# A change to a kernel

A Trainium2 kernel in raw Bass. Each change is traced through the code before it is run; then its result is given, and at the end why.

## The inputs

From the reference program:

~~~python
kernel_name = 'mk_audio_tower_d1_tok_audfeat512_r4_70044e'
~~~

The reference program's inputs, by name, type and shape:

~~~text
x: float32 [32, 750, 8]
L0_tok_W: float32 [128, 128]
L0_tok_b: float32 [128]
L0_attn_ln_g: float32 [1]
L0_attn_uv_w: float32 [640, 128]
L0_attn_uv_b: float32 [640]
L0_attn_gamma: float32 [2, 128]
L0_attn_beta: float32 [2, 128]
L0_attn_w_bias: float32 [255]
L0_attn_o_w: float32 [128, 256]
L0_attn_o_b: float32 [128]
L0_ffn_weight: float32 [128, 128]
~~~

## The kernel

This version passes the check below. Lines that stand in the diff are not repeated here, as marked.

~~~python
import numpy as np
import concourse.bass as bass
import concourse.mybir as mybir
# ... lines 4 to 9 stand in the diff
AX = mybir.AxisListType.X
SEQS, FRAMES, CHANNELS = 32, 750, 8
PATCH, STRIDE = 16, 8
S = (FRAMES - PATCH) // STRIDE + 1
D = 128
E = 256
GB = 4
G = SEQS // GB
T = GB * S
TILE = (0, 128, T - 128)
NT = len(TILE)
REPEAT = 2 * 128 - TILE[2]
EPS = 1e-5
FP8_MAX = 448.0
EXPONENT_BITS = 0x7F800000
LEAST_EXPONENT = 2.0 ** -6
ROUNDER = 1.5 * 2.0 ** 20
(C_BU0, C_BU1, C_BBASE, C_GQ, C_GK, C_BQ, C_BK, C_GQS, C_GKS, C_BQS, C_BKS, C_LNG) = range(12)
NCOL = 12
R_B, R_OB, R_VB, NROW = 0, D, 2 * D, 2 * D + E
K_ID, K_COS, K_SIN, NCONST = 0, D, D + S, D + 2 * S
def build(nc, patches, tok_w, uv_t, o_t, ffn_w, cols, rows, bias_t, consts, out):
    ctx = ExitStack()
    with ctx:
        def sb(name, shape, dt=F32):
            return ctx.enter_context(nc.sbuf_tensor(name, shape, dt))
        def sem(name):
# ... lines 37 to 42 stand in the diff
        con = sb("con", [128, NCONST])
        biasT = sb("biasT", [S, S])
        rowf = sb("rowf", [3, NROW])
        rowr = sb("rowr", [3, NROW])
        rowp = sb("rowp", [3, 3, NROW], BF16)
        rowa = sb("rowa", [3, NROW], BF16)
        rowb = sb("rowb", [3, NROW], BF16)
        row3 = sb("row3", [3, NROW], BF16)
        ones3 = sb("ones3", [3, 128], BF16)
# ... lines 52 to 64 stand in the diff
        psin = [sb(f"psin{p}", [D, T]) for p in (0, 1)]
        qT = [sb(f"qT{p}", [D, T]) for p in (0, 1)]
        kT = [sb(f"kT{p}", [D, T]) for p in (0, 1)]
        uT = [sb(f"uT{p}", [128, 2, T]) for p in (0, 1)]
        vv = [sb(f"vv{p}", [S, GB, E]) for p in (0, 1)]
# ... lines 70 to 75 stand in the diff
        mv1, mv2 = sb("mv1", [128, NT, 2]), sb("mv2", [128, NT, 2])
        guard = sb("guard", [128, NT])
        powin1, powin2 = sb("powin1", [128, 2 * NT]), sb("powin2", [128, NT])
        rr1, rr2 = sb("rr1", [128, 2 * NT]), sb("rr2", [128, NT])
        nmr2 = sb("nmr2", [128, NT])
        ra1 = sb("ra1", [128, NT])
        nmra = sb("nmra", [128, NT])
        rxg = sb("rxg", [128, NT])
        nmrx = sb("nmrx", [128, NT])
        h2 = sb("h2", [128, G * NT * D])
        yT = sb("yT", [D, G * T])
        amax = sb("amax", [128, G])
        wmag = sb("wmag", [128, 8])
        xmag = sb("xmag", [128, 8])
# ... lines 90 to 108 stand in the diff
        res_ready, xn_ready, xnT_ready, relu_ready, silu_done, yT_ready, xs_ready, z_ready = (
            sem(n) for n in ("res_ready", "xn_ready", "xnT_ready", "relu_ready", "silu_done", "yT_ready", "xs_ready",
                             "z_ready"))
# ... lines 112 to 122 stand in the diff
        class Group:
            def __init__(self, half, c):
                self.half, self.c = half, c
                self.par = c % 2
                self.n = 2 * half + c
                self.pair = half + c // 2
            def __add__(self, d):
                return Group(self.half, self.c + d)
            def there(self):
                return not isinstance(self.n, int) or 0 <= self.n < G
        def wait(eng, s, value):
            if not isinstance(value, int) or value > 0:
                eng.wait_ge(s, value)
        def wait_apart(eng, s, value, passed, count):
            eng.wait_ge(passed, count)
            wait(eng, s, value)
        FIRST, LOOP_FROM, LOOP_TO, LAST = -3, 1, 5, G
        def steps(eng, step):
            for k in range(FIRST, LOOP_FROM):
                step(Group(0, k))
            with eng.Fori(0, (LOOP_TO - LOOP_FROM) // 2) as i:
                step(Group(i, LOOP_FROM))
# ... lines 145 to 156 stand in the diff
            return ap.rearrange("p (b s) -> p b s", b=GB)
        def every_seq(ap, n=128):
            return ap.unsqueeze(1).to_broadcast([n, GB, S])
        @block.sync
        def _(sp):
# ... lines 162 to 171 stand in the diff
                if g.there() and g.c >= 2:
                    wait(sp, h_ready, g.n - 1)
                    load_x(g)
                g = k + 1
                if g.there():
                    wait(sp, silu_done, 5 * g.n + 1)
                    for lo, hi in ((0, 64), (64, 0)):
                        sp.dma_start(bswp[g.par][lo:lo + 64, :], base[g.par][hi:hi + 64, :]).then_inc(swapped[g.par], 16)
            steps(sp, step)
            with sp.Fori(0, G) as g:
                wait_apart(sp, out_ready, g + 1, tokw_in, 16)
                rows_of = h2[:, bass.ts(g, NT * D)].rearrange("p (j d) -> p j d", j=NT)
                to = out[bass.ts(g, T), :]
                sp.dma_start(to[0:256, :].rearrange("(j p) d -> p j d", p=128), rows_of[:, 0:2, :]).then_inc(out_done, 16)
                sp.dma_start(to[256:T, :], rows_of[REPEAT:128, 2, :]).then_inc(out_done, 16)
            sp.wait_ge(out_done, 32 * G)
        @block.tensor
        def _(pe):
            mm = nc.tensor.matmul
# ... lines 191 to 225 stand in the diff
                    if g.c == 0:
# ... lines 227 to 243 stand in the diff
                                      per_batch(kern[g.par], b), start=True, stop=True)
                        last.then_inc(kv_ready, 1)
# ... lines 246 to 254 stand in the diff
                        pe.wait_ge(con_in, 16)
                    wait(pe, xn_ready, g.n + 1)
                    for j, t0 in enumerate(TILE):
                        last = nc.tensor.transpose(tr_ps[:, t0:t0 + 128], xn[g.par][:, j, :], ident)
                    last.then_inc(xt_ready, 1)
                g = k
# ... lines 261 to 302 stand in the diff
            def step(k):
                g = k + 1
                if g.there():
                    if g.c == 0:
# ... lines 307 to 337 stand in the diff
                             bias=col[:, C_BU0 + c:C_BU0 + c + 1])
# ... lines 339 to 345 stand in the diff
                    run(yT[:, bass.ts(g.n, T)], tr_ps[:, 0:T], ACT.Copy).then_inc(yT_ready, 1)
# ... lines 347 to 378 stand in the diff
                if g.there():
                    wait(pool, silu_done, 5 * g.n + 1)
# ... lines 381 to 396 stand in the diff
                    nc.gpsimd.tensor_tensor(by_seq(psin[g.par][:, :]), by_seq(bswp[g.par][:, :]),
                                            every_seq(con[:, K_SIN:K_SIN + S]), ALU.mult).then_inc(p_ready, 1)
                g = k + -1
                if g.there():
                    wait_apart(pool, offset2_ready, g.n + 1, con_in, 16)
                    for j in range(NT):
                        last = nc.gpsimd.tensor_scalar(yn[g.par][:, j, :], hcur[g.par][:, j * D:(j + 1) * D],
                                                       rr2[:, j:j + 1], nmr2[:, j:j + 1], ALU.mult, ALU.add)
                    last.then_inc(yn_ready, 1)
                g = k + 3
                if g.there():
# ... lines 408 to 421 stand in the diff
            done = [0]
            def link(ins):
                done[0] += 1
                ins.then_inc(setup, 1)
                dve.wait_ge(setup, done[0])
            v.memset(ones3[:, :], 1.0).then_inc(ones_ready, 1)
            dve.wait_ge(row_in, 16)
            link(v.tensor_copy(rowp[:, 0, :], rowf[:, :]))
            link(v.tensor_tensor(rowr[:, :], rowf[:, :], rowp[:, 0, :], ALU.subtract))
            link(v.tensor_copy(rowp[:, 1, :], rowr[:, :]))
            link(v.tensor_tensor(rowp[:, 2, :], rowr[:, :], rowp[:, 1, :], ALU.subtract))
            dve.wait_ge(con_in, 16)
            link(v.tensor_scalar(rowa[:, :], rowp[:, 0, :], con[0:3, 0:1], None, ALU.mult))
# ... lines 435 to 452 stand in the diff
                dve.wait_ge(wmax_all, 1)
# ... lines 454 to 470 stand in the diff
                    if g.c == 0:
                        dve.wait_ge(col_in, 16)
                    wait(dve, pow1_ready, g.n + 1)
                    v.tensor_scalar(rxg[:, :], rr1[:, NT:], col[:, C_LNG:C_LNG + 1], None, ALU.mult).then_inc(gain_ready, 1)
                    v.tensor_scalar(ra1[:, :], rr1[:, 0:NT], 1.0, None, ALU.add)
# ... lines 476 to 488 stand in the diff
                    last.then_inc(raw2, 1)
                    v.tensor_copy(h2[:, bass.ts(g.n, NT * D)], hcur[g.par][:, :]).then_inc(h2_kept, 1)
                    wait_apart(dve, raw2, g.n + 1, con_in, 16)
                    for j in range(NT):
                        last = v.bn_aggr(mv2[:, j, :], bn2[:, j, :])
# ... lines 494 to 516 stand in the diff
                        last = v.bn_aggr(mv1[:, j, :], bn1[:, j, :])
                    last.then_inc(mean1, 1)
                    wait(dve, mean1, g.n + 1)
                    v.tensor_scalar(guard[:, :], mv1[:, :, 1], EPS * EPS, EPS * EPS * EPS,
                                    ALU.mult, ALU.add).then_inc(guard1, 1)
# ... lines 522 to 527 stand in the diff
                    for c in range(2):
                        wait(dve, kv_ready, 2 * g.n + c + 1)
                        v.scalar_tensor_tensor(prod[g.par][:, c, :], kv_ps[c][:, 0:T], 1.0 / D, uT[g.par][:, c, :],
                                               ALU.mult, ALU.mult).then_inc(prod_ready, 1)
                g = k + 1
                if g.there():
                    wait(dve, p_ready, g.n + 1)
                    wait(dve, half_ready, g.n + 1)
                    for to, gs in ((qT, C_GQS), (kT, C_GKS)):
# ... lines 537 to 569 stand in the diff
    angle = (np.arange(S, dtype=np.float32)[None, :] * frequency[:, None]).astype(np.float64)
    cos, sin = np.cos(angle).astype(np.float32), np.sin(angle).astype(np.float32)
    return np.concatenate([np.eye(128, dtype=np.float32), np.concatenate([cos, cos]),
                           np.concatenate([-sin, sin])], axis=1)
def kernel(x, L0_tok_W, L0_tok_b, L0_attn_ln_g, L0_attn_uv_w, L0_attn_uv_b, L0_attn_gamma, L0_attn_beta,
           L0_attn_w_bias, L0_attn_o_w, L0_attn_o_b, L0_ffn_weight):
    import concourse.bacc as bacc
    from concourse.bass_utils import run_bass_kernel_spmd
    a = [np.asarray(t) for t in (x, L0_tok_b, L0_attn_ln_g, L0_attn_uv_w, L0_attn_uv_b, L0_attn_gamma,
                                 L0_attn_beta, L0_attn_w_bias, L0_attn_o_w, L0_attn_o_b)]
    x, tok_b, ln_g, uv_w, uv_b, gamma, beta, w_bias, o_w, o_b = a
    token = np.arange(S)[:, None] * STRIDE * CHANNELS + np.arange(PATCH * CHANNELS)[None, :]
    patches = x.reshape(SEQS, FRAMES * CHANNELS)[:, token]
    swap = np.roll(np.arange(D), D // 2)
    vectors = [uv_b[0:128], uv_b[128:256], uv_b[2 * E:], gamma[0], gamma[1], beta[0], beta[1],
               gamma[0][swap], gamma[1][swap], beta[0][swap], beta[1][swap], np.repeat(ln_g, D)]
    row = np.concatenate([tok_b, o_b, uv_b[E:2 * E]])
    toeplitz = np.arange(S)[:, None] - np.arange(S)[None, :] + (S - 1)
    arrays = {
        "patches": patches.transpose(2, 0, 1).reshape(D, SEQS * S),
        "tok_w": np.asarray(L0_tok_W),
        "uv_t": uv_w.T,
        "o_t": o_w.T,
        "ffn_w": np.asarray(L0_ffn_weight),
        "cols": np.stack(vectors, axis=1),
        "rows": np.stack([row, row, row]),
        "bias_t": w_bias[toeplitz],
        "consts": shape_constants(),
    }
    arrays = {k: np.ascontiguousarray(t) for k, t in arrays.items()}
    nc = bacc.Bacc("TRN2", target_bir_lowering=False, num_devices=1)
    args = [nc.dram_tensor(k, t.shape, F32, kind="ExternalInput").ap() for k, t in arrays.items()]
    out = nc.dram_tensor("out", (SEQS * S, D), F32, kind="ExternalOutput").ap()
    build(nc, *args, out)
    r = run_bass_kernel_spmd(nc, [arrays], core_ids=[0])
    return r.results[0]["out"].reshape(SEQS, S, D)
~~~

## The check

Each version is built for the chip and then run in the instruction-level simulator with its race detector on. The run must end, and the outputs must be finite and agree with the reference within bounds. A version can fail by a data race, a semaphore race, a deadlock, NaN or inf, wrong values, a read of memory that it has not written, or a refusal by the build. The simulator fills memory that was never written with NaN and refuses most reads of bytes that still belong to an earlier tile.

## Change 1, to the kernel above

~~~diff
--- before.py
+++ after.py
@@ -4,6 +4,7 @@
 from concourse.alu_op_type import AluOpType as ALU
 from contextlib import ExitStack
 F32 = mybir.dt.float32
+F32R = mybir.dt.float32r
 BF16 = mybir.dt.bfloat16
 I32 = mybir.dt.int32
 ACT = mybir.ActivationFunctionType
@@ -37,6 +38,7 @@
             return ctx.enter_context(nc.semaphore(name))
         wtok = sb("wtok", [D, D])
         wuv = sb("wuv", [D, 2 * E + D])
+        wuvh, wuvl = sb("wuvh", [D, 2 * E + D], F32R), sb("wuvl", [D, 2 * E + D], F32R)
         wo = sb("wo", [128, 2, D])
         wffn = sb("wffn", [D, D])
         col = sb("col", [128, NCOL])
@@ -52,13 +54,12 @@
         tq = sb("tq", [128, S])
         tk = sb("tk", [128, S])
         expo = sb("expo", [128, 2 * NT])
-        identb = sb("identb", [S, S], BF16)
-        bias3 = sb("bias3", [S, 3, S], BF16)
-        biasr = sb("biasr", [S, S])
+        warm = sb("warm", [128, 2])
         ident = con[:, K_ID:K_ID + 128]
         xT = [sb(f"xT{p}", [D, T]) for p in (0, 1)]
         xn = [sb(f"xn{p}", [128, NT, D]) for p in (0, 1)]
-        xnT = [sb(f"xnT{p}", [D, T]) for p in (0, 1)]
+        xnTh = [sb(f"xnTh{p}", [D, T], F32R) for p in (0, 1)]
+        xnTl = [sb(f"xnTl{p}", [D, T], F32R) for p in (0, 1)]
         base = [sb(f"base{p}", [D, T]) for p in (0, 1)]
         bswp = [sb(f"bswp{p}", [D, T]) for p in (0, 1)]
         pcos = [sb(f"pcos{p}", [D, T]) for p in (0, 1)]
@@ -70,6 +71,7 @@
         kern = [sb(f"kern{p}", [S, T]) for p in (0, 1)]
         prod = [sb(f"prod{p}", [128, 2, T]) for p in (0, 1)]
         yn = [sb(f"yn{p}", [128, NT, D]) for p in (0, 1)]
+        ssum = sb("ssum", [S, T])
         relu = sb("relu", [S, T])
         hcur = [sb(f"hcur{p}", [128, NT * D]) for p in (0, 1)]
         bn1, bn2 = sb("bn1", [128, NT, 6]), sb("bn2", [128, NT, 6])
@@ -90,19 +92,21 @@
         wexp = sb("wexp", [128, D], I32)
         wrnd = sb("wrnd", [128, 3, D])
         wq = sb("wq", [128, D], BF16)
-        expn = sb("expn", [128, T], I32)
-        magic = sb("magic", [128, T])
-        summed = sb("summed", [128, T])
-        yq = [sb(f"yq{p}", [128, T], BF16) for p in (0, 1)]
+        expn = sb("expn", [128, 2 * T], I32)
+        magic = sb("magic", [128, 2 * T])
+        summed = sb("summed", [128, 2 * T])
+        yq = [sb(f"yq{p}", [128, 2 * T], BF16) for p in (0, 1)]
         zz = [sb(f"zz{p}", [128, NT * D]) for p in (0, 1)]
         bank = [ctx.enter_context(nc.psum_tensor(f"bank{i}", [128, 512], F32)) for i in range(8)]
-        h_ps, tr_ps, ring, s_ps, kv_ps, o_ps = bank[0], bank[1], bank[2:4], bank[4], bank[5:7], bank[7]
+        h_ps, tr_ps, ring, kv_ps, so_ps = (bank[0], bank[4]), bank[1], bank[2:4], bank[5:7], bank[7]
+        ffn_ps = [ring, kv_ps]
         x_in = [sem(f"x_in{p}") for p in (0, 1)]
         tokw_in, uv_in, misc_in = sem("tokw_in"), sem("uv_in"), sem("misc_in")
         row_in, col_in, con_in, bias_in, ffnw_in = (sem(n) for n in ("row_in", "col_in", "con_in", "bias_in", "ffnw_in"))
         swapped = [sem(f"swapped{p}") for p in (0, 1)]
         setup, rows_ready, ropes_ready, wq_ready = sem("setup"), sem("rows_ready"), sem("ropes_ready"), sem("wq_ready")
         expo_ready, ones_ready = sem("expo_ready"), sem("ones_ready")
+        warm_ready, wuvh_ready, wuvl_ready = sem("warm_ready"), sem("wuvh_ready"), sem("wuvl_ready")
         wmax_part, wmax_all, xmax_part, xmax_all = (sem(n) for n in ("wmax_part", "wmax_all", "xmax_part", "xmax_all"))
         h_ready, xt_ready, ring_ready, qk_ready, kv_ready, o_ready, yt_ready, ffn_ready = (
             sem(n) for n in ("h_ready", "xt_ready", "ring_ready", "qk_ready", "kv_ready", "o_ready", "yt_ready", "ffn_ready"))
@@ -112,11 +116,12 @@
         cos_ready, p_ready, pow1_ready, pow2_ready, kern_ready, yn_ready, out_ready = (
             sem(n) for n in ("cos_ready", "p_ready", "pow1_ready", "pow2_ready", "kern_ready", "yn_ready", "out_ready"))
         (raw1, mean1, guard1, powin1_ready, gain_ready, scale_ready, raw2, mean2, powin2_ready, offset2_ready,
-         prod_ready, half_ready, rope_ready, h2_ready, h2_kept, q_exp, q_magic, q_sum, yq_ready, scales_ready,
-         bias_ready) = (
+         prod_ready, half_ready, rope_ready, h2_ready, h2_kept, sum_ready, low_ready, q_exp, q_magic, q_sum, yq_ready, scales_ready,
+         out_scale_ready) = (
             sem(n) for n in ("raw1", "mean1", "guard1", "powin1_ready", "gain_ready", "scale_ready", "raw2", "mean2",
                              "powin2_ready", "offset2_ready", "prod_ready", "half_ready", "rope_ready", "h2_ready",
-                             "h2_kept", "q_exp", "q_magic", "q_sum", "yq_ready", "scales_ready", "bias_ready"))
+                             "h2_kept", "sum_ready", "low_ready", "q_exp", "q_magic", "q_sum", "yq_ready",
+                             "scales_ready", "out_scale_ready"))
         amax_ready = sem("amax_ready")
         out_done = sem("out_done")
         block = ctx.enter_context(nc.Block())
@@ -145,12 +150,6 @@
                 step(Group(i, LOOP_FROM + 1))
             for k in range(LOOP_TO, LAST + 1):
                 step(Group(0, k))
-        def pairs(eng, one):
-            one(Group(0, 0))
-            one(Group(0, 1))
-            with eng.Fori(0, G // 2 - 1) as i:
-                one(Group(i, 2))
-                one(Group(i, 3))
         def per_batch(ap, b):
             return ap[:, b * S:(b + 1) * S]
         def by_seq(ap):
@@ -162,10 +161,9 @@
             def load_x(g):
                 sp.dma_start(xT[g.par][:, :], patches[:, bass.ts(g.n, T)]).then_inc(x_in[g.par], 16)
             load_x(Group(0, 0))
-            sp.dma_start(rowf[:, :], rows).then_inc(row_in, 16)
+            sp.dma_start(wuv[:, :], uv_t).then_inc(uv_in, 16)
+            load_x(Group(0, 1))
             sp.dma_start(con[:, :], consts).then_inc(con_in, 16)
-            load_x(Group(0, 1))
-            sp.dma_start(wuv[:, :], uv_t).then_inc(uv_in, 16)
             sp.dma_start(wo[:, :, :], o_t.rearrange("(c p) d -> p c d", p=128)).then_inc(misc_in, 16)
             def step(k):
                 g = k + 3
@@ -191,35 +189,29 @@
             def ring_use(g, j):
                 wait(pe, silu_done, 5 * g.n + j - 1)
                 return ring[(g.c + j) % 2]
+            def split_product(to, w, x, first, last):
+                mm(to, w[0], x[0], start=first, stop=False)
+                mm(to, w[1], x[0], start=False, stop=False)
+                return mm(to, w[0], x[1], start=False, stop=last)
+            def project_features(g, j, lo):
+                ps = ring_use(g, j)
+                w = wuvh[:, lo:lo + 128], wuvl[:, lo:lo + 128]
+                split_product(ps[:, 0:T], w, (xnTh[g.par][:, :], xnTl[g.par][:, :]), True, True).then_inc(ring_ready, 1)
             def step(k):
                 g = k + 1
                 if g.there():
-                    wait(pe, xnT_ready, g.n + 1)
                     if g.c == 0:
-                        pe.wait_ge(uv_in, 16)
-                    ps = ring_use(g, 0)
-                    mm(ps[:, 0:T], wuv[:, 2 * E:], xnT[g.par][:, :], start=True, stop=True).then_inc(ring_ready, 1)
+                        pe.wait_ge(wuvl_ready, 1)
+                    wait(pe, low_ready, g.n + 1)
+                    project_features(g, 0, 2 * E)
                 g = k
                 if g.there():
-                    if g.c == 0:
-                        pe.wait_ge(bias_ready, 1)
-                    wait(pe, relu_ready, g.n)
-                    for part in range(3):
-                        mm(s_ps[0:S, 0:T], identb[:, :], every_seq(bias3[:, part, :], S), start=(part == 0), stop=False)
+                    wait(pe, h2_ready, g.n)
                     wait(pe, rope_ready, g.n + 1)
                     for b in range(GB):
-                        last = mm(per_batch(s_ps[0:S, :], b), per_batch(kT[g.par], b), per_batch(qT[g.par], b),
-                                  start=False, stop=(b == GB - 1))
+                        last = mm(per_batch(so_ps[0:S, :], b), per_batch(kT[g.par], b), per_batch(qT[g.par], b),
+                                  start=True, stop=True)
                     last.then_inc(qk_ready, 1)
-                g = k + 1
-                if g.there():
-                    for half in range(2):
-                        ps = ring_use(g, 1 + half)
-                        for b2 in range(2):
-                            to = ps[0:S, b2 * E:(b2 + 1) * E]
-                            mm(to, ones3[:, 0:S], row3[:, R_VB:R_VB + E], start=True, stop=False)
-                            last = mm(to, per_batch(xnT[g.par], 2 * half + b2), wuv[:, E:2 * E], start=False, stop=True)
-                        last.then_inc(ring_ready, 1)
                 g = k + 3
                 if g.there():
                     wait(pe, x_in[g.par], 16 * (g.pair + 1))
@@ -227,17 +219,31 @@
                         pe.wait_ge(tokw_in, 16)
                         pe.wait_ge(ones_ready, 1)
                         pe.wait_ge(rows_ready, 1)
-                    wait(pe, res_ready, g.n)
+                    wait(pe, res_ready, g.n - 1)
+                    ps = h_ps[g.par]
+                    mm(ps[:, 0:NT * D].rearrange("p (j d) -> p j d", j=NT), ones3[:, :],
+                       row3[:, R_B:R_B + D].unsqueeze(1).to_broadcast([3, NT, D]), start=True, stop=False)
                     for j, t0 in enumerate(TILE):
-                        to = h_ps[:, j * D:(j + 1) * D]
-                        mm(to, ones3[:, :], row3[:, R_B:R_B + D], start=True, stop=False)
-                        last = mm(to, xT[g.par][:, t0:t0 + 128], wtok[:, :], start=False, stop=True)
+                        last = mm(ps[:, j * D:(j + 1) * D], xT[g.par][:, t0:t0 + 128], wtok[:, :],
+                                  start=False, stop=(j == NT - 1))
                     last.then_inc(h_ready, 1)
+                g = k + 1
+                if g.there():
+                    for half in range(2):
+                        ps = ring_use(g, 1 + half)
+                        mm(ps[0:S, :].rearrange("p (b e) -> p b e", b=2), ones3[:, 0:S],
+                           row3[:, R_VB:R_VB + E].unsqueeze(1).to_broadcast([3, 2, E]), start=True, stop=False)
+                        for b2 in range(2):
+                            b = 2 * half + b2
+                            x = per_batch(xnTh[g.par], b), per_batch(xnTl[g.par], b)
+                            last = split_product(ps[0:S, b2 * E:(b2 + 1) * E], x, (wuvh[:, E:2 * E], wuvl[:, E:2 * E]),
+                                                 False, b2 == 1)
+                        last.then_inc(ring_ready, 1)
                 g = k
                 if g.there():
-                    wait(pe, kern_ready, g.n + 1)
                     wait(pe, silu_done, 5 * g.n + 3)
                     wait(pe, prod_ready, 2 * g.n)
+                    wait(pe, kern_ready, g.n + 1)
                     for c in range(2):
                         for b in range(GB):
                             last = mm(per_batch(kv_ps[c], b), vv[g.par][:, b, c * 128:(c + 1) * 128],
@@ -246,9 +252,7 @@
                 g = k + 1
                 if g.there():
                     for c in range(2):
-                        ps = ring_use(g, 3 + c)
-                        mm(ps[:, 0:T], wuv[:, c * 128:(c + 1) * 128], xnT[g.par][:, :],
-                           start=True, stop=True).then_inc(ring_ready, 1)
+                        project_features(g, 3 + c, c * 128)
                 g = k + 2
                 if g.there():
                     if g.c == 0:
@@ -261,42 +265,47 @@
                 if g.there():
                     if g.c == 0:
                         pe.wait_ge(misc_in, 16)
-                    wait(pe, h2_ready, g.n)
                     wait(pe, prod_ready, 2 * g.n + 2)
+                    mm(so_ps[:, 0:NT * D].rearrange("p (j d) -> p j d", j=NT), ones3[:, :],
+                       row3[:, R_OB:R_OB + D].unsqueeze(1).to_broadcast([3, NT, D]), start=True, stop=False)
                     for j, t0 in enumerate(TILE):
-                        to = o_ps[:, j * D:(j + 1) * D]
-                        mm(to, ones3[:, :], row3[:, R_OB:R_OB + D], start=True, stop=False)
                         for c in range(2):
-                            last = mm(to, prod[g.par][:, c, t0:t0 + 128], wo[:, c, :], start=False, stop=(c == 1))
+                            last = mm(so_ps[:, j * D:(j + 1) * D], prod[g.par][:, c, t0:t0 + 128], wo[:, c, :],
+                                      start=False, stop=(j == NT - 1 and c == 1))
                     last.then_inc(o_ready, 1)
                 g = k + -1
                 if g.there():
                     wait(pe, yn_ready, g.n + 1)
                     if (g + 3).there():
-                        wait(pe, xnT_ready, g.n + 4)
+                        wait(pe, low_ready, g.n + 4)
                     else:
-                        wait(pe, xnT_ready, G)
+                        wait(pe, low_ready, G)
                         wait(pe, yT_ready, g.n)
                     for j, t0 in enumerate(TILE):
                         last = nc.tensor.transpose(tr_ps[:, t0:t0 + 128], yn[g.par][:, j, :], ident)
                     last.then_inc(yt_ready, 1)
             steps(pe, step)
             pe.wait_ge(wq_ready, 1)
-            def ffn(g):
-                wait(pe, yq_ready, g.n + 1)
-                wait(pe, z_ready, g.n - 1)
-                for j, t0 in enumerate(TILE):
-                    last = mm(ring[g.par][:, j * D:(j + 1) * D], yq[g.par][:, t0:t0 + 128], wq[:, :],
-                              start=True, stop=True)
-                last.then_inc(ffn_ready, 1)
-            pairs(pe, ffn)
+            for q in range(G // 2):
+                wait(pe, z_ready, 2 * (q - 1))
+                pe.wait_ge(yq_ready, q + 1)
+                for g in range(2):
+                    for j, t0 in enumerate(TILE):
+                        last = mm(ffn_ps[q % 2][g][:, j * D:(j + 1) * D], yq[q % 2][:, g * T + t0:g * T + t0 + 128],
+                                  wq[:, :], start=True, stop=True)
+                    last.then_inc(ffn_ready, 1)
         @block.scalar
         def _(act):
             run = nc.scalar.activation
+            act.dma_start(rowf[:, :], rows).then_inc(row_in, 16)
             act.dma_start(wtok[:, :], tok_w).then_inc(tokw_in, 16)
             act.dma_start(col[:, :], cols).then_inc(col_in, 16)
+            act.dma_start(biasT[:, :], bias_t).then_inc(bias_in, 16)
             act.dma_start(wffn[:, :], ffn_w).then_inc(ffnw_in, 16)
-            act.dma_start(biasT[:, :], bias_t).then_inc(bias_in, 16)
+            act.wait_ge(warm_ready, 1)
+            run(warm[:, 1:2], warm[:, 0:1], ACT.Silu)
+            act.wait_ge(uv_in, 16)
+            run(wuvh[:, :], wuv[:, :], ACT.Copy).then_inc(wuvh_ready, 1)
             def silu(g, j, to, src, **kw):
                 wait(act, ring_ready, 5 * g.n + j + 1)
                 run(to, src, ACT.Silu, **kw).then_inc(silu_done, 1)
@@ -307,31 +316,33 @@
                         act.wait_ge(col_in, 16)
                     wait(act, p_ready, g.n - 1)
                     silu(g, 0, base[g.par][:, :], ring[g.c % 2][:, 0:T], bias=col[:, C_BBASE:C_BBASE + 1])
+                g = k
+                if g.there():
+                    wait(act, kern_ready, g.n)
+                    wait(act, sum_ready, g.n + 1)
+                    run(relu[:, :], ssum[:, :], ACT.Relu).then_inc(relu_ready, 1)
                 g = k + 2
                 if g.there():
                     wait(act, scale_ready, g.n + 1)
                     wait(act, xt_ready, g.n - 1)
                     for j in range(NT):
-                        last = run(xn[g.par][:, j, :], h_ps[:, j * D:(j + 1) * D], ACT.Identity,
+                        last = run(xn[g.par][:, j, :], h_ps[g.par][:, j * D:(j + 1) * D], ACT.Identity,
                                    scale=rxg[:, j:j + 1], bias=nmrx[:, j:j + 1])
                     last.then_inc(xn_ready, 1)
-                g = k
-                if g.there():
-                    wait(act, kern_ready, g.n)
-                    wait(act, qk_ready, g.n + 1)
-                    run(relu[:, :], s_ps[0:S, 0:T], ACT.Relu).then_inc(relu_ready, 1)
-                g = k + 2
-                if g.there():
-                    for j in range(NT):
-                        last = run(h2[:, bass.ds(g.n * (NT * D) + j * D, D)], h_ps[:, j * D:(j + 1) * D], ACT.Identity,
-                                   scale=ra1[:, j:j + 1], bias=nmra[:, j:j + 1])
-                    last.then_inc(res_ready, 1)
                 g = k + 1
                 if g.there():
                     wait(act, kv_ready, 2 * (g.n - 1))
                     for half in range(2):
                         silu(g, 1 + half, vv[g.par][:, 2 * half:2 * half + 2, :],
                              ring[(g.c + 1 + half) % 2][0:S, :].rearrange("p (b e) -> p b e", b=2))
+                g = k + 2
+                if g.there():
+                    for j in range(NT):
+                        last = run(h2[:, bass.ds(g.n * (NT * D) + j * D, D)], h_ps[g.par][:, j * D:(j + 1) * D],
+                                   ACT.Identity, scale=ra1[:, j:j + 1], bias=nmra[:, j:j + 1])
+                    last.then_inc(res_ready, 1)
+                g = k + 1
+                if g.there():
                     wait(act, prod_ready, 2 * (g.n - 1))
                     for c in range(2):
                         silu(g, 3 + c, uT[g.par][:, c, :], ring[(g.c + 3 + c) % 2][:, 0:T],
@@ -339,7 +350,7 @@
                 g = k + 2
                 if g.there():
                     wait(act, xt_ready, g.n + 1)
-                    run(xnT[g.par][:, :], tr_ps[:, 0:T], ACT.Copy).then_inc(xnT_ready, 1)
+                    run(xnTh[g.par][:, :], tr_ps[:, 0:T], ACT.Copy).then_inc(xnT_ready, 1)
                 g = k + -1
                 if g.there():
                     wait(act, yt_ready, g.n + 1)
@@ -347,32 +358,30 @@
             steps(act, step)
             act.wait_ge(yT_ready, G)
             act.wait_ge(scales_ready, 1)
-            def scale_in(g):
-                y = yT[:, bass.ts(g.n, T)]
+            def scale_in(q):
+                y = yT[:, bass.ts(q, 2 * T)]
                 run(y, y, ACT.Copy, scale=xmag[:, 2:3]).then_inc(xs_ready, 1)
-            def scale_out(g):
-                wait(act, ffn_ready, g.n + 1)
-                wait(act, out_ready, g.n - 1)
-                run(zz[g.par][:, :], ring[g.par][:, 0:NT * D], ACT.Copy, scale=xmag[:, 4:5]).then_inc(z_ready, 1)
-            scale_in(Group(0, 0))
-            scale_in(Group(0, 1))
-            scale_out(Group(0, 0))
-            scale_in(Group(0, 2))
-            scale_out(Group(0, 1))
-            with act.Fori(0, G // 2 - 2) as i:
-                scale_in(Group(i, 3))
-                scale_out(Group(i, 2))
-                scale_in(Group(i, 4))
-                scale_out(Group(i, 3))
-            scale_in(Group(0, G - 1))
-            scale_out(Group(0, G - 2))
-            scale_out(Group(0, G - 1))
+            def scale_out(q):
+                for g in range(2):
+                    n = 2 * q + g
+                    act.wait_ge(ffn_ready, n + 1)
+                    wait(act, out_ready, n - 1)
+                    run(zz[g][:, :], ffn_ps[q % 2][g][:, 0:NT * D], ACT.Copy, scale=xmag[:, 4:5]).then_inc(z_ready, 1)
+            scale_in(0)
+            scale_in(1)
+            act.wait_ge(out_scale_ready, 1)
+            scale_out(0)
+            scale_in(2)
+            scale_out(1)
+            scale_in(3)
+            scale_out(2)
         @block.gpsimd
         def _(pool):
+            nc.gpsimd.memset(warm[:, :], 0.0).then_inc(warm_ready, 1)
             nc.gpsimd.memset(expo[:, :], -0.5).then_inc(expo_ready, 1)
-            pool.wait_ge(wmax_part, 1)
-            nc.gpsimd.partition_all_reduce(wmag[:, 1:2], wmag[:, 0:1], 128, bass.bass_isa.ReduceOp.max).then_inc(wmax_all, 1)
             pool.wait_ge(expo_ready, 1)
+            pool.wait_ge(wuvh_ready, 1)
+            nc.gpsimd.tensor_tensor(wuvl[:, :], wuv[:, :], wuvh[:, :].bitcast(F32), ALU.subtract).then_inc(wuvl_ready, 1)
             pool.wait_ge(con_in, 16)
             def step(k):
                 g = k + 1
@@ -381,16 +390,16 @@
                     wait(pool, rope_ready, g.n - 1)
                     nc.gpsimd.tensor_tensor(by_seq(pcos[g.par][:, :]), by_seq(base[g.par][:, :]),
                                             every_seq(con[:, K_COS:K_COS + S]), ALU.mult).then_inc(cos_ready, 1)
-                g = k + -1
-                if g.there():
-                    wait(pool, powin2_ready, g.n + 1)
-                    nc.gpsimd.tensor_tensor(rr2[:, :], powin2[:, :], expo[:, 0:NT], ALU.pow).then_inc(pow2_ready, 1)
                 g = k
                 if g.there():
                     if not (g + 1).there():
                         wait(pool, prod_ready, 2 * (g.n - 1))
                     wait(pool, relu_ready, g.n + 1)
                     nc.gpsimd.tensor_tensor(kern[g.par][:, :], relu[:, :], relu[:, :], ALU.mult).then_inc(kern_ready, 1)
+                g = k + -1
+                if g.there():
+                    wait(pool, powin2_ready, g.n + 1)
+                    nc.gpsimd.tensor_tensor(rr2[:, :], powin2[:, :], expo[:, 0:NT], ALU.pow).then_inc(pow2_ready, 1)
                 g = k + 1
                 if g.there():
                     wait(pool, swapped[g.par], 32 * (g.pair + 1))
@@ -408,14 +417,15 @@
                     wait(pool, powin1_ready, g.n + 1)
                     nc.gpsimd.tensor_tensor(rr1[:, :], powin1[:, :], expo[:, :], ALU.pow).then_inc(pow1_ready, 1)
             steps(pool, step)
+            pool.wait_ge(wmax_part, 1)
+            nc.gpsimd.partition_all_reduce(wmag[:, 1:2], wmag[:, 0:1], 128, bass.bass_isa.ReduceOp.max).then_inc(wmax_all, 1)
             pool.wait_ge(xmax_part, 1)
             nc.gpsimd.partition_all_reduce(xmag[:, 1:2], xmag[:, 0:1], 128, bass.bass_isa.ReduceOp.max).then_inc(xmax_all, 1)
-            def add_out(g):
-                wait(pool, z_ready, g.n + 1)
-                h = h2[:, bass.ts(g.n, NT * D)]
-                nc.gpsimd.tensor_tensor(h, zz[g.par][:, :], h, ALU.add).then_inc(out_ready, 1)
             pool.wait_ge(h2_kept, G)
-            pairs(pool, add_out)
+            for n in range(G - 2):
+                pool.wait_ge(z_ready, n + 1)
+                h = h2[:, bass.ts(n, NT * D)]
+                nc.gpsimd.tensor_tensor(h, zz[n % 2][:, :], h, ALU.add).then_inc(out_ready, 1)
         @block.vector
         def _(dve):
             v = nc.vector
@@ -435,18 +445,13 @@
             link(v.scalar_tensor_tensor(rowb[:, :], rowp[:, 1, :], con[0:3, 1:2], rowa[:, :], ALU.mult, ALU.add))
             v.scalar_tensor_tensor(row3[:, :], rowp[:, 2, :], con[0:3, 2:3], rowb[:, :],
                                    ALU.mult, ALU.add).then_inc(rows_ready, 1)
-            def ropes_and_weights():
+            def ropes_of_beta():
                 dve.wait_ge(col_in, 16)
                 for t, b, bs in ((tq, C_BQ, C_BQS), (tk, C_BK, C_BKS)):
                     link(v.tensor_scalar(t[:, :], con[:, K_COS:K_COS + S], col[:, b:b + 1], None, ALU.mult))
                     link(v.scalar_tensor_tensor(t[:, :], con[:, K_SIN:K_SIN + S], col[:, bs:bs + 1], t[:, :],
                                                 ALU.mult, ALU.add))
-                dve.wait_ge(bias_in, 16)
-                link(v.tensor_copy(bias3[:, 0, :], biasT[:, :]))
-                link(v.tensor_tensor(biasr[:, :], biasT[:, :], bias3[:, 0, :], ALU.subtract))
-                link(v.tensor_copy(bias3[:, 1, :], biasr[:, :]))
-                v.tensor_copy(identb[:, :], con[0:S, 0:S])
-                v.tensor_tensor(bias3[:, 2, :], biasr[:, :], bias3[:, 1, :], ALU.subtract).then_inc(bias_ready, 1)
+            def weight_maximum():
                 dve.wait_ge(ffnw_in, 16)
                 v.tensor_reduce(wmag[:, 0:1], wffn[:, :], AX, ALU.max, apply_absolute_value=True).then_inc(wmax_part, 1)
             def quantise_weight():
@@ -454,17 +459,20 @@
                 link(v.tensor_scalar(wmag[:, 5:6], wmag[:, 1:2], 1e-12, None, ALU.max))
                 link(v.reciprocal(wmag[:, 6:7], wmag[:, 5:6]))
                 link(v.tensor_scalar(wmag[:, 2:3], wmag[:, 6:7], FP8_MAX, None, ALU.mult))
-                link(v.reciprocal(wmag[:, 3:4], wmag[:, 2:3]))
+                v.reciprocal(wmag[:, 3:4], wmag[:, 2:3])
                 link(v.tensor_scalar(wrnd[:, 0, :], wffn[:, :], wmag[:, 2:3], FP8_MAX, ALU.mult, ALU.min))
                 link(v.tensor_scalar(wexp[:, :], wrnd[:, 0, :].bitcast(I32), EXPONENT_BITS, None, ALU.bitwise_and))
                 link(v.tensor_scalar(wrnd[:, 1, :], wexp[:, :].bitcast(F32), LEAST_EXPONENT, ROUNDER, ALU.max, ALU.mult))
                 link(v.tensor_tensor(wrnd[:, 2, :], wrnd[:, 0, :], wrnd[:, 1, :], ALU.add))
                 v.tensor_tensor(wq[:, :], wrnd[:, 2, :], wrnd[:, 1, :], ALU.subtract).then_inc(wq_ready, 1)
             def step(k):
-                if isinstance(k.n, int) and k.n == -2:
-                    ropes_and_weights()
-                if isinstance(k.n, int) and k.n == -1:
-                    quantise_weight()
+                g = k + -1
+                if g.there():
+                    if not (g + 1).there():
+                        wait(dve, res_ready, g.n + 1)
+                    wait(dve, o_ready, g.n + 1)
+                    v.tensor_tensor(hcur[g.par][:, :], so_ps[:, 0:NT * D], h2[:, bass.ts(g.n, NT * D)],
+                                    ALU.add).then_inc(h2_ready, 1)
                 g = k + 2
                 if g.there():
                     mean = mv1[:, :, 0]
@@ -476,13 +484,17 @@
                     v.scalar_tensor_tensor(nmra[:, :], mean, -1.0, rr1[:, 0:NT], ALU.mult, ALU.mult)
                     wait(dve, gain_ready, g.n + 1)
                     v.scalar_tensor_tensor(nmrx[:, :], mean, -1.0, rxg[:, :], ALU.mult, ALU.mult).then_inc(scale_ready, 1)
-                g = k + -1
-                if g.there():
+                g = k
+                if g.there():
+                    if g.c == 0:
+                        dve.wait_ge(bias_in, 16)
                     if not (g + 1).there():
-                        wait(dve, res_ready, g.n + 1)
-                    wait(dve, o_ready, g.n + 1)
-                    v.tensor_tensor(hcur[g.par][:, :], o_ps[:, 0:NT * D], h2[:, bass.ts(g.n, NT * D)],
-                                    ALU.add).then_inc(h2_ready, 1)
+                        wait(dve, relu_ready, g.n)
+                    wait(dve, qk_ready, g.n + 1)
+                    v.tensor_tensor(by_seq(ssum[:, :]), by_seq(so_ps[0:S, 0:T]), every_seq(biasT[:, :], S),
+                                    ALU.add).then_inc(sum_ready, 1)
+                g = k + -1
+                if g.there():
                     wait(dve, h2_ready, g.n + 1)
                     for j in range(NT):
                         last = v.bn_stats(bn2[:, j, :], hcur[g.par][:, j * D:(j + 1) * D])
@@ -494,23 +506,11 @@
                     last.then_inc(mean2, 1)
                     wait(dve, mean2, g.n + 1)
                     v.tensor_scalar(powin2[:, :], mv2[:, :, 1], EPS, None, ALU.add).then_inc(powin2_ready, 1)
-                g = k + 1
-                if g.there():
-                    wait(dve, cos_ready, g.n + 1)
-                    for to, t, gg in ((qT, tq, C_GQ), (kT, tk, C_GK)):
-                        last = v.scalar_tensor_tensor(by_seq(to[g.par][:, :]), by_seq(pcos[g.par][:, :]), col[:, gg:gg + 1],
-                                                      every_seq(t[:, :]), ALU.mult, ALU.add)
-                    last.then_inc(half_ready, 1)
-                g = k + -1
-                if g.there():
-                    wait(dve, pow2_ready, g.n + 1)
-                    v.scalar_tensor_tensor(nmr2[:, :], mv2[:, :, 0], -1.0, rr2[:, :],
-                                           ALU.mult, ALU.mult).then_inc(offset2_ready, 1)
                 g = k + 3
                 if g.there():
                     wait(dve, h_ready, g.n + 1)
                     for j in range(NT):
-                        last = v.bn_stats(bn1[:, j, :], h_ps[:, j * D:(j + 1) * D])
+                        last = v.bn_stats(bn1[:, j, :], h_ps[g.par][:, j * D:(j + 1) * D])
                     last.then_inc(raw1, 1)
                     wait_apart(dve, raw1, g.n + 1, con_in, 16)
                     for j in range(NT):
@@ -522,6 +522,18 @@
                     v.tensor_scalar(powin1[:, 0:NT], mv1[:, :, 1], EPS, None, ALU.add)
                     wait(dve, guard1, g.n + 1)
                     v.tensor_tensor(powin1[:, NT:], mv1[:, :, 1], guard[:, :], ALU.max).then_inc(powin1_ready, 1)
+                g = k + 1
+                if g.there():
+                    wait(dve, cos_ready, g.n + 1)
+                    for to, t, gg in ((qT, tq, C_GQ), (kT, tk, C_GK)):
+                        last = v.scalar_tensor_tensor(by_seq(to[g.par][:, :]), by_seq(pcos[g.par][:, :]), col[:, gg:gg + 1],
+                                                      every_seq(t[:, :]), ALU.mult, ALU.add)
+                    last.then_inc(half_ready, 1)
+                g = k + -1
+                if g.there():
+                    wait(dve, pow2_ready, g.n + 1)
+                    v.scalar_tensor_tensor(nmr2[:, :], mv2[:, :, 0], -1.0, rr2[:, :],
+                                           ALU.mult, ALU.mult).then_inc(offset2_ready, 1)
                 g = k
                 if g.there():
                     wait(dve, silu_done, 5 * g.n + 5)
@@ -537,33 +549,52 @@
                         last = v.scalar_tensor_tensor(to[g.par][:, :], psin[g.par][:, :], col[:, gs:gs + 1],
                                                       to[g.par][:, :], ALU.mult, ALU.add)
                     last.then_inc(rope_ready, 1)
+                g = k + 2
+                if g.there():
+                    wait(dve, xnT_ready, g.n + 1)
+                    v.tensor_tensor(xnTl[g.par][:, :], tr_ps[:, 0:T], xnTh[g.par][:, :].bitcast(F32),
+                                    ALU.subtract).then_inc(low_ready, 1)
                 g = k + -1
                 if g.there():
                     wait(dve, yn_ready, g.n + 1)
                     v.tensor_reduce(amax[:, bass.ds(g.n, 1)], yn[g.par][:, :, :].rearrange("p j d -> p (j d)"), AX,
                                     ALU.max, apply_absolute_value=True).then_inc(amax_ready, 1)
+                if isinstance(k.n, int) and k.n == -2:
+                    ropes_of_beta()
+                if isinstance(k.n, int) and k.n == 0:
+                    weight_maximum()
+                if isinstance(k.n, int) and k.n == G:
+                    quantise_weight()
             steps(dve, step)
             dve.wait_ge(amax_ready, G)
             v.tensor_reduce(xmag[:, 0:1], amax[:, :], AX, ALU.max).then_inc(xmax_part, 1)
             dve.wait_ge(xmax_all, 1)
             link(v.tensor_scalar(xmag[:, 5:6], xmag[:, 1:2], 1e-12, None, ALU.max))
             link(v.reciprocal(xmag[:, 6:7], xmag[:, 5:6]))
-            link(v.tensor_scalar(xmag[:, 2:3], xmag[:, 6:7], FP8_MAX, None, ALU.mult))
+            v.tensor_scalar(xmag[:, 2:3], xmag[:, 6:7], FP8_MAX, None, ALU.mult).then_inc(scales_ready, 1)
+            dve.wait_ge(scales_ready, 1)
             link(v.reciprocal(xmag[:, 3:4], xmag[:, 2:3]))
-            v.tensor_scalar(xmag[:, 4:5], xmag[:, 3:4], wmag[:, 3:4], None, ALU.mult).then_inc(scales_ready, 1)
-            def round_in(g):
-                x = yT[:, bass.ts(g.n, T)]
-                wait(dve, xs_ready, g.n + 1)
+            v.tensor_scalar(xmag[:, 4:5], xmag[:, 3:4], wmag[:, 3:4], None, ALU.mult).then_inc(out_scale_ready, 1)
+            for q in range(G // 2):
+                x = yT[:, bass.ts(q, 2 * T)]
+                dve.wait_ge(xs_ready, q + 1)
                 v.tensor_scalar(expn[:, :], x.bitcast(I32), EXPONENT_BITS, None, ALU.bitwise_and).then_inc(q_exp, 1)
-                wait(dve, q_exp, g.n + 1)
+                dve.wait_ge(q_exp, q + 1)
                 v.tensor_scalar(magic[:, :], expn[:, :].bitcast(F32), LEAST_EXPONENT, ROUNDER,
                                 ALU.max, ALU.mult).then_inc(q_magic, 1)
-                wait(dve, q_magic, g.n + 1)
+                dve.wait_ge(q_magic, q + 1)
                 v.tensor_tensor(summed[:, :], x, magic[:, :], ALU.add).then_inc(q_sum, 1)
-                wait(dve, q_sum, g.n + 1)
-                wait(dve, ffn_ready, g.n - 1)
-                v.tensor_tensor(yq[g.par][:, :], summed[:, :], magic[:, :], ALU.subtract).then_inc(yq_ready, 1)
-            pairs(dve, round_in)
+                dve.wait_ge(q_sum, q + 1)
+                wait(dve, ffn_ready, 2 * (q - 1))
+                v.tensor_tensor(yq[q % 2][:, :], summed[:, :], magic[:, :], ALU.subtract).then_inc(yq_ready, 1)
+            for g in range(2):
+                n = G - 2 + g
+                h = h2[:, bass.ts(n, NT * D)]
+                dve.wait_ge(ffn_ready, n + 1)
+                if g == 0:
+                    dve.wait_ge(out_scale_ready, 1)
+                v.scalar_tensor_tensor(h, ffn_ps[(G // 2 - 1) % 2][g][:, 0:NT * D], xmag[:, 4:5], h,
+                                       ALU.mult, ALU.add).then_inc(out_ready, 1)
 def shape_constants():
     half = D // 2
     frequency = (10000.0 ** (np.arange(half) / half)).astype(np.float32)
~~~

### Trace

**Step 1. The hunks, in order.**
- F32R dtype; `wuvh`, `wuvl`, `warm`, `ssum`, `xnTh`, `xnTl` added; `identb`, `bias3`, `biasr`, `xnT` removed.
- `expn`, `magic`, `summed`, `yq` widened to 2T = 736 columns.
- Banks: `h_ps` = banks 0 and 4, `so_ps` = bank 7 for scores and output projection, `ffn_ps = [ring, kv_ps]`.
- New semaphores: `warm_ready`, `wuvh_ready`, `wuvl_ready`, `sum_ready`, `low_ready`, `out_scale_ready`. `bias_ready` and `pairs` go.
- Input DMAs reordered.
- PE: split F32R products, bias rows as one broadcast matmul per bank, new order within a step, `res_ready` wait lowered from `g.n` to `g.n - 1`, FFN in four pairs.
- ACT: reordered; relu reads `ssum`; FFN scaling in pairs, `scale_out` for q = 0..2 only.
- Pool: weight maximum moved to the end; adds only `range(G - 2)`.
- DVE: bias sum, low half, moved helpers; final two groups added on DVE with `.then_inc(out_ready, 1)`.

Constants: S = 92, T = 368, NT = 3, G = 8.

**Step 2. Split weights.** `wuvh` is written by ACT after `uv_in`. Pool writes `wuvl` after `wuvh_ready`, and PE waits `wuvl_ready` at group 0 before its first projection. Both matmul operands are F32R. Every byte has a writer before its first read.

**Step 3. PSUM flags.** A feature product is start, then two accumulations. The V product has one bias matmul with `start=True` over [92, 512], exactly one 2 KiB bank, then accumulations with `start=False`. The h and output banks do the same over 384 columns. The Trainium skill's PSUM page says `start`'s clear covers the whole bank on the touched quadrants, so one start per bank is a sound form here. The four score matmuls each start, but none accumulates, so cleared bits cost nothing.

**Step 4. Does `so_ps` get overwritten early?** Scores of g wait `h2_ready` ≥ g, so the output of g-1 has been read. The output of g waits `prod_ready` ≥ 2g+2; `prod` needs `kv_ready`, which needs `kern_ready`, which needs relu and so `sum_ready`. The DVE read of the scores is finished by then.

**Step 5. Does the weaker `res_ready` wait expose anything?** Bank: h of g reuses the bank of g-2, and `res_ready` ≥ g-1 covers groups 0..g-2. The statistics are the harder case: DVE overwrites `rxg`, `ra1`, `nmra` and `nmrx` for g, while ACT may still read those of g-1. In the previous step DVE ran the low half of g-1, which waits `xnT_ready` ≥ g. ACT issues that copy after its `res` activations of g-1, and ScalarE is strict FIFO. At k = -1, g = 1 the wait is `xnT_ready` ≥ 1, so group 0 is covered.

**Step 6. `tr_ps` and xnT halves.** PE transposes `yn` of k-1 only after `low_ready` ≥ k+3 (in the last three steps `low_ready` ≥ G and `yT_ready` ≥ k-1), so both readers of the xn transpose are done. The next xn transpose follows `xn_ready` of k+3, which ACT issues after `yT` of k-1. ACT rewrites `xnTh` for k+2 after waiting for the last ring result of k+1, and DVE's `xnTl` write follows `xnT_ready`. All PE reads of group k precede both.

**Step 7. Deadlock in the new order?** In step k, DVE's sum needs the scores, which need the low half of k+1 and rope of k, both from step k-1. PE kv needs kern, which needs that sum. DVE's low half needs the xn transposes, which PE issues before the output projection. `quantise_weight` runs at k = 8 and waits `wmax_all`; Pool raises it after its own steps, needing only `wmax_part` from k = 0. No cycle appears.

**Step 8. `ssum` and relu.** DVE rewrites `ssum` for g after `kv_ready` of g-1, which implies relu of g-1 is done. ACT rewrites `relu` after `kern_ready` ≥ g.

**Step 9. FFN pairs.** q = 0 uses banks 2 and 3, q = 1 banks 5 and 6. q = 2 waits `z_ready` ≥ 2 and q = 3 waits `z_ready` ≥ 4, so the banks are free. The highest `yq` column is 368 + 240 + 128 = 736, in range. `yq` reuse waits `ffn_ready` ≥ 2(q-1). DVE reads kv banks for n = 6, 7 after `ffn_ready` ≥ 7 and 8.

**Step 10. Who increments `out_ready`?** Pool does it for n = 0..5, and DVE now does it for n = 6, 7. The waiters are SP (`wait_apart(sp, out_ready, g + 1, ...)`) and ACT (`wait(act, out_ready, n - 1)`). Is DVE's increment ordered after Pool's six? DVE waits `ffn_ready` ≥ 7 and `out_scale_ready`. PE's q = 3 matmuls wait `z_ready` ≥ 4 and `yq_ready` ≥ 4. The fourth z, n = 3, needed `out_ready` ≥ 2, that is, Pool adds 0 and 1 only. Nothing there requires Pool adds 2..5.

**Step 11. Following it.** After z of n = 3, `out_ready` may stand at 2. PE can finish q = 3, and DVE's n = 6 and 7 can raise it to 4 while Pool has done only adds 0 and 1. SP's waits for 3 and 4 then pass, and the DMAs read `h2` groups 2 and 3 before Pool adds to them. ACT's wait of 4 before n = 5 can likewise pass while Pool still reads `zz[1]` of n = 3. Could ACT order it? ACT does not gate DVE past `z_ready` 4; z of n = 4 and 5 is not awaited by DVE or by PE. No printed line in DVE's tail waits on Pool for those adds.

**Step 12. Remaining DVE tail.** `wmag[:, 3:4]` lost its link, but later linked DVE instructions complete before its read. `xmag[:, 4:5]` is awaited through `out_scale_ready` by both ACT and DVE. Space growth is about 14 KiB against removed buffers, with no sign of a limit.

**Step 13. Weighing.** The fault is that one counting semaphore is raised by two unordered engines while waiters count on Pool order. It exists on the dependency graph whatever the timing. The data races on `h2` and `zz` are its consequences, possible only on some schedules. A semaphore race on `out_ready` is forecast first, with a data race as second choice.

Verdict before the run: it fails with a semaphore race (chance of passing: 5 in 100).

### Result

The version failed with a semaphore race.

~~~text
SemaphoreRace: DVE (I-1580) increments semaphore 147:out_ready from 6 to 7 and is not ordered after SP (I-1604)'s wait for it >= 3, which can be met by Pool (I-1090) (incremented it to 3) and also by this update: on hardware the wait may pass after either.
~~~

## Trying a fix

Steps 10 and 11 found it: the message's DVE increment of `out_ready` from 6 to 7 is the n = 6 tail add, unordered against Pool's increment to 3 that SP's wait counts. A DVE wait for Pool's G - 2 = 6 increments orders both DVE increments and keeps both adds.

~~~diff
--- before.py
+++ after.py
@@ -594,4 +594,5 @@
                 if g == 0:
                     dve.wait_ge(out_scale_ready, 1)
+                    dve.wait_ge(out_ready, G - 2)
                 v.scalar_tensor_tensor(h, ffn_ps[(G // 2 - 1) % 2][g][:, 0:NT * D], xmag[:, 4:5], h,
                                        ALU.mult, ALU.add).then_inc(out_ready, 1)
~~~

Only Pool can raise `out_ready` to 6, so both DVE increments follow all those that the SP and ACT waits up to 6 count. The SP wait for 7 counts DVE's first increment, and the second follows it on the same engine. A deadlock is the new risk: Pool's add of n = 5 needs `z_ready` 6, whose ACT and PE producers need only DVE work that precedes this wait. A hidden second fault is the larger doubt. Chance of passing: 88 in 100.

The patched version passed the check.

The run confirms that with `dve.wait_ge(out_ready, G - 2)` the semaphore race is gone and no deadlock or hidden fault follows in the simulator; the patched version was not run on a chip. The patch cures the fault and keeps both DVE adds. It gives up their freedom to run beside Pool's adds 2 to 5. A count of DVE's own, with SP's waits for the last two groups moved to it, would keep that.

## Why change 1 failed

For a wait for at least a count, an increment that the wait did not count is safe when it is ordered after the wait, or after the increments that the wait counted. It races when it is ordered after neither and the wait can also be met by it in place of a counted one, as here. Before the change Pool raised all eight counts of `out_ready` in its own order, so the count named the finished group. By the code a chip could be harmed: SP could store `h2` of group 2 before Pool's add, and ACT could rewrite `zz` while Pool reads it (not run).

The trace in hindsight. Steps 10 and 11 decided it, and they hold. The recount agrees: `wait(act, out_ready, n - 1)` gives 2 for n = 3, so Pool adds 0 and 1 alone are certain, and SP's wait for 3 is the first open one.

The first message settles that the unordered increments are reported as a semaphore race. The `h2` and `zz` races in step 13 were not reported, and the patched version lacks their cause, since DVE raises `out_ready` only after Pool's six increments. "No sign of a limit" in step 12 was a guess without a total, and the build went through.

To carry over. When part of a loop's work moves to another engine, check whether its completion increments still feed the same counting semaphore. If waiters read the count as "group n is done", each increment of the new engine that a wait does not count must be ordered after the increments that the wait counts, or after the wait itself; otherwise the new engine needs its own semaphore.
